# A change to a kernel

A Trainium2 kernel in Tile. Each change is traced through the code before it is run; then its result is given, and at the end why.

## The inputs

From the reference program:

~~~python
kernel_name = 'mk_seq_preln_d1_jaxref_r4_3aadac'
_drawn_inputs = setup_inputs
def setup_inputs(seed: int=0):
    np.random.seed(seed)
    _w = jnp.asarray
    def _L0_attn_setup():
        import jax, jax.numpy as jnp
        import numpy as np
        B, S, D = (4, 256, 512)
        H, G = (16, 2)
        HD = D // H
        def rotate_half(x):
            x1, x2 = (x[..., :x.shape[-1] // 2], x[..., x.shape[-1] // 2:])
            return jnp.concatenate([-x2, x1], axis=-1)
        key = jax.random.key(seed)
        ks = jax.random.split(key, 9)
        scale = 0.02
        return {'x': jax.random.normal(ks[0], (B, S, D), jnp.float32), 'wq': jax.random.normal(ks[1], (D, D), jnp.float32) * scale, 'bq': jnp.zeros((D,), jnp.float32), 'wk': jax.random.normal(ks[2], (D, G * HD), jnp.float32) * scale, 'bk': jnp.zeros((G * HD,), jnp.float32), 'wv': jax.random.normal(ks[3], (D, G * HD), jnp.float32) * scale, 'bv': jnp.zeros((G * HD,), jnp.float32), 'wo': jax.random.normal(ks[4], (D, D), jnp.float32) * scale, 'bo': jnp.zeros((D,), jnp.float32)}
    _L0_attn_in = _L0_attn_setup()
    def _L0_ffn_setup():
        import jax, jax.numpy as jnp
        import numpy as np
        E4M3_MAX = 448.0
        def _quant_e4m3(t):
            amax = jnp.max(jnp.abs(t)).astype(jnp.float32)
            scale = jnp.maximum(amax / E4M3_MAX, 1e-12)
            fp8 = (t.astype(jnp.float32) / scale).astype(jnp.float8_e4m3fn)
            return (fp8, scale)
        def _scaled_mm(a_fp8, b_fp8, sa, sb):
            acc = jnp.matmul(a_fp8.astype(jnp.float32), b_fp8.astype(jnp.float32))
            return (acc * (sa * sb)).astype(jnp.bfloat16)
        key = jax.random.key(seed)
        k1, k2 = jax.random.split(key)
        x = jax.random.normal(k1, (4, 512, 512), dtype=jnp.bfloat16)
        weight = (jax.random.normal(k2, (512, 512), dtype=jnp.bfloat16) * 0.02).astype(jnp.bfloat16)
        return {'x': x, 'weight': weight}
    _L0_ffn_in = _L0_ffn_setup()
    _d = {'L0_attn_x': _L0_attn_in['x'], 'L0_attn_wq': _L0_attn_in['wq'], 'L0_attn_bq': _L0_attn_in['bq'], 'L0_attn_wk': _L0_attn_in['wk'], 'L0_attn_bk': _L0_attn_in['bk'], 'L0_attn_wv': _L0_attn_in['wv'], 'L0_attn_bv': _L0_attn_in['bv'], 'L0_attn_wo': _L0_attn_in['wo'], 'L0_attn_bo': _L0_attn_in['bo'], 'L0_ffn_weight': _L0_ffn_in['weight']}
    _x0 = _d['L0_attn_x']
    _d['L0_attn_x'] = jax.random.normal(jax.random.fold_in(jax.random.key(seed), 1), (2, 2048, 512), dtype=_x0.dtype)
    del _x0
    return _d
def setup_inputs(seed=0):
    import zlib
    import numpy as np
    out = dict(_drawn_inputs(seed))
    spreads = {'L0_attn_bq': (0.0, 0.8),
     'L0_attn_bk': (0.0, 0.8),
     'L0_attn_bv': (0.0, 0.1),
     'L0_attn_bo': (0.0, 0.1)}
    factors = {'L0_attn_wq': 8.0, 'L0_attn_wk': 8.0, 'L0_attn_wv': 8.0}
    for name, (base, spread) in spreads.items():
        noise = np.random.default_rng([zlib.crc32(name.encode()), seed]).standard_normal(out[name].shape)
        drawn = base * np.exp(spread * noise) if base else spread * noise
        out[name] = jnp.asarray(drawn.astype(out[name].dtype))
    for name, factor in factors.items():
        out[name] = (out[name] * factor).astype(out[name].dtype)
    return out
~~~

## The kernel

This version passes the check below. Lines that stand in the diff are not repeated here, as marked.

~~~python
from contextlib import ExitStack
import concourse.bass as bass
import concourse.tile as tile
from concourse import bass_isa, mybir
from concourse._compat import with_exitstack
from concourse.masks import make_identity
F32 = mybir.dt.float32
F32R = mybir.dt.float32r
BF16 = mybir.dt.bfloat16
U32 = mybir.dt.uint32
AF = mybir.ActivationFunctionType
ALU = mybir.AluOpType
AX = mybir.AxisListType
P = 128
HEADS = 16
GROUPS = 2
HD = 32
TB = 512
NT = TB // P
EPS = 1e-5
E4M3_MAX = 448.0
@with_exitstack
def preln_attn_fp8_ffn_kernel(
    ctx: ExitStack,
    tc: tile.TileContext,
    x: bass.AP,
    wq: bass.AP,
    bq: bass.AP,
    wk: bass.AP,
    bk: bass.AP,
    wv: bass.AP,
    bv: bass.AP,
    wo: bass.AP,
    bo: bass.AP,
    w_ffn: bass.AP,
    cos_t: bass.AP,
    sin_t: bass.AP,
    rot_t: bass.AP,
    out: bass.AP,
):
    nc = tc.nc
    B, S, D = x.shape
    NB = S // TB
    NTS = S // P
    NKB = S // TB
    DC = D // P
    NBLK = B * NB
    QUADS = HEADS // 4
    KD = GROUPS * HD
    SCALE = 1.0 / HD
# ... lines 51 to 66 stand in the diff
    dram = ctx.enter_context(tc.tile_pool(name="dram", bufs=1, space=bass.MemoryType.DRAM))
    ps_t = ctx.enter_context(tc.tile_pool(name="ps_t", bufs=1, space=bass.MemoryType.PSUM))
    ps_s = ctx.enter_context(tc.tile_pool(name="ps_s", bufs=2, space=bass.MemoryType.PSUM))
    ps_av = ctx.enter_context(tc.tile_pool(name="ps_av", bufs=1, space=bass.MemoryType.PSUM))
    ps_work = ctx.enter_context(tc.tile_pool(name="ps_work", bufs=1, space=bass.MemoryType.PSUM))
    def t2(name, dtype=F32):
        return w2.tile([P, TB], dtype, tag="w2", name=name)
    spread = [0]
    def bank(name, dtype=F32):
        shape = [P, TB * 4 // mybir.dt.size(dtype)] if dtype != F32 else [P, TB]
        if attending[0]:
            return ps_work.tile(shape, dtype, tag="work", name=name)
        if name[:2] in ("pk", "pq"):
            pool, tag = (ps_av, "av") if name[1] == "k" else (ps_work, "work")
            return pool.tile(shape, dtype, tag=tag, name=name)
        spread[0] += 1
        return ps_t.tile(shape, dtype, tag="EO"[spread[0] % 2], name=name)
    x_in = x.rearrange("b (n t p) d -> (b n) p t d", t=NT, p=P)
    y_out = out.rearrange("b (n t p) d -> (b n) p t d", t=NT, p=P)
    def load_x(n, name):
        t = xpool.tile([P, NT, D], F32, tag="x", name=f"x_{name}_{n}")
        nc.sync.dma_start(t, x_in[n])
        return t
    x_kv = {0: load_x(0, "kv")}
    wkv_sb = const.tile([P, DC, 2 * KD], F32, tag="wkv", name="wkv_sb")
    nc.scalar.dma_start(wkv_sb[:, :, :KD], wk.rearrange("(c p) n -> p c n", p=P))
    nc.scalar.dma_start(wkv_sb[:, :, KD:], wv.rearrange("(c p) n -> p c n", p=P))
    bkv_sb = const.tile([2 * KD, 1], F32, tag="bkv", name="bkv_sb")
    bq_sb = const.tile([P, DC], F32, tag="bq", name="bq_sb")
    with nc.allow_non_contiguous_dma(reason="biases onto partitions"):
        nc.scalar.dma_start(bkv_sb[:KD], bk.rearrange("(p o) -> p o", o=1))
        nc.scalar.dma_start(bkv_sb[KD:], bv.rearrange("(p o) -> p o", o=1))
    rot_sb = const.tile([P, P], F32, tag="rot", name="rot_sb")
    nc.scalar.dma_start(rot_sb, rot_t)
    attending = [False]
    def load_tables(n):
        blk = n % NB
        if attending[0]:
            csb = cs.tile([P, 2, TB], F32, tag="cs", name=f"cs_{n}")
        else:
            csb = papool.tile([P, 2, TB], F32, tag="pa", name=f"cs_{n}")
        nc.sync.dma_start(csb[:, 0, :], cos_t[:, blk * TB : (blk + 1) * TB])
        nc.sync.dma_start(csb[:, 1, :], sin_t[:, blk * TB : (blk + 1) * TB])
        return csb
    tables = {0: load_tables(0)}
    x_kv[1] = load_x(1, "kv")
    wq_sb = const.tile([P, DC, D], F32, tag="wq", name="wq_sb")
    nc.scalar.dma_start(wq_sb, wq.rearrange("(c p) n -> p c n", p=P))
    with nc.allow_non_contiguous_dma(reason="biases onto partitions"):
        nc.scalar.dma_start(bq_sb, bq.rearrange("(c p) -> p c", p=P))
    tables[1] = load_tables(1)
    x_kv[2] = load_x(2, "kv")
    wo_sb = const.tile([P, DC, D], F32, tag="wo", name="wo_sb")
    bo_sb = const.tile([P, D], F32, tag="bo", name="bo_sb")
    ident = const.tile([P, P], F32, tag="ident", name="ident")
    make_identity(nc, ident)
    ident_bf = const.tile([P, P], BF16, tag="ident_bf", name="ident_bf")
    nc.vector.tensor_copy(ident_bf, ident)
    neg_half = const.tile([P, NT], F32, tag="neg_half", name="neg_half")
    nc.gpsimd.memset(neg_half, -0.5)
    ones = const.tile([P, HD], F32, tag="ones", name="ones")
    nc.gpsimd.memset(ones, 1.0)
    sel = const.tile([P, 4, P], F32R, tag="sel", name="sel")
    nc.gpsimd.memset(sel.bitcast(F32), 0.0)
    for j in range(4):
        nc.gpsimd.memset(sel[j * HD : j * HD + 2, j, :].bitcast(F32), -1.0)
    mrow = const.tile([P, HB], F32R, tag="mrow", name="mrow")
    nc.gpsimd.memset(mrow.bitcast(F32), 0.0)
    def layernorm_stats(src, mean, rstd, name, tiles=range(NT)):
# ... lines 136 to 145 stand in the diff
        nc.vector.tensor_copy(mean[:, at], mv[:, at, 0])
        nc.gpsimd.tensor_tensor(rstd[:, at], var[:, at], neg_half[:, at], ALU.pow)
    def quantized_scale(amax, scale, inv, name):
        across = bank(f"across_{name}")
        nc.tensor.transpose(across[:1, :P], amax, ident)
        whole = small.tile([1, 1], F32, tag="whole", name=f"whole_{name}")
        nc.vector.tensor_reduce(whole, across[:1, :P], AX.X, ALU.max)
        down = bank(f"down_{name}")
        nc.tensor.matmul(down[:, :1], sel[:1, 0, :].bitcast(F32), whole, start=True, stop=True)
        nc.vector.tensor_scalar(scale, down[:, :1], -1.0 / E4M3_MAX, 1e-12, ALU.mult, ALU.max)
        nc.vector.reciprocal(inv, scale)
    def round_e4m3(dst, v, magic):
        nc.vector.tensor_scalar(
# ... lines 159 to 164 stand in the diff
        hi = t2(f"hi_{name}", F32R)
        lo = t2(f"lo_{name}", F32R)
        nc.scalar.copy(hi[:rows], src)
        nc.gpsimd.tensor_tensor(lo[:rows], src, hi[:rows].bitcast(F32), ALU.subtract)
        return hi, lo
    mean1 = const.tile([P, NBLK, NT], F32, tag="mean1", name="mean1")
    rstd1 = const.tile([P, NBLK, NT], F32, tag="rstd1", name="rstd1")
    def normalized(n, xt, xnT, name):
        def normalize(i):
            if attending[0]:
                xn = t2(f"xn_{name}_{i}")
            else:
                xn = ppool.tile([P, 2, TB], F32, tag="p", name=f"xn_{name}_{i}")[:, 0, :]
            nc.vector.tensor_scalar(
                xn,
                xt[:, i, :],
                mean1[:, n, i : i + 1],
                rstd1[:, n, i : i + 1],
                ALU.subtract,
# ... lines 184 to 209 stand in the diff
    def rope(dst, q, u, rows, csb):
        nc.gpsimd.tensor_tensor(q[:rows], q[:rows], csb[:rows, 0, :], ALU.mult)
        nc.gpsimd.tensor_tensor(dst, u[:rows], q[:rows], ALU.add)
    stacked = {
        what: keys.tile([P, GROUPS, S], F32R, tag=what, name=what) for what in ("kS", "dkS")
    }
    halves_far = {
        (what, b): dram.tile([KD, 2, S], F32, tag=f"{what}_far_{b}", name=f"{what}_far_{b}")
        for what in ("kS", "dkS")
        for b in range(B)
    }
    vX = {}
    kx = const.tile([KD, BACK + TB], F32, tag="kx", name="kx")
    def stack(dst, src):
        for r, part in enumerate(src):
            nc.sync.dma_start(dst(slice(r * HD, (r + 1) * HD)).bitcast(F32), part)
    def fetch_keys(what, b, g):
        far = halves_far[what, b]
        stack(
            lambda rows: stacked[what][rows, g, :],
            [far[g * HD : (g + 1) * HD, h, :] for h in (0, 0, 1, 1)],
        )
    xnT_far = {
        n: dram.tile([P, DC, TB], F32, tag=f"xnT_far_{n}", name=f"xnT_far_{n}")
        for n in range(1, NBLK)
    }
    def load_xnT(n):
        t = xpool.tile([P, DC, TB], F32, tag="x", name=f"xnT_q_{n}")
        nc.sync.dma_start(t, xnT_far[n])
        return t
# ... lines 240 to 246 stand in the diff
        if b not in vX:
            vX[b] = wide.tile([P, NTS, GROUPS, HD], F32, tag="vX", name=f"vX_{b}", bufs=2)
        pk = bank(f"pk_{n}")
        yield from product(pk, lambda c: wkv_sb[:, c, :], lambda c: xnT[:, c, :])
        if blk == 0:
            nc.gpsimd.memset(kx[:, :BACK], 0.0)
        else:
# ... lines 254 to 262 stand in the diff
        nc.scalar.copy(
            vX[b][:, blk * NT : (blk + 1) * NT, :, :].rearrange("p i g d -> p i (g d)"),
# ... lines 265 to 273 stand in the diff
                src = t2(f"dk_{n}")[:KD]
                nc.gpsimd.tensor_tensor(src, kx[:, BACK:], kx[:, :TB], ALU.subtract)
            far = halves_far[what, b]
            for h, part in enumerate(halves(src, KD, f"{what}_{n}")):
                nc.sync.dma_start(far[:, h, cols], part[:KD].bitcast(F32))
            if b == 0:
                far = far.rearrange("(g d) h t -> d h g t", g=GROUPS)
                stack(
# ... lines 282 to 288 stand in the diff
        for m in range(QUADS):
            pq = bank(f"pq_{n}_{m}")
            yield from product(
                pq, lambda c, m=m: wq_sb[:, c, m * P : (m + 1) * P], lambda c: xnT[:, c, :]
# ... lines 293 to 302 stand in the diff
    def stack_queries(k):
        n, quad = quads[k]
        hi, lo = halves(q_raw.pop((n, quad)), P, f"q_{n}_{quad}")
        qst[k] = wide.tile([P, 4, TB], F32R, tag="qst", name=f"qst_{k}", bufs=2)
        far = dram.tile([P, 2, TB], F32, tag=f"q_far_{k % 2}", name=f"q_far_{k}")
        for h, part in enumerate((hi, lo)):
            nc.sync.dma_start(far[:, h, :], part.bitcast(F32))
        far = far.rearrange("(j d) h t -> d h j t", j=4)
        stack(lambda rows: qst[k][rows, :, :], [far[:, h, :, :] for h in (0, 1, 0, 1)])
    def batch(k):
        return quads[k][0] // NB
    def group(k):
        return quads[k][1] // (QUADS // GROUPS)
    def scores_for_maxima():
        for u, (k, half) in enumerate(units):
            part = small.tile([P, HT, 4, NKB], F32, tag="part", name=f"part_{u}", bufs=3)
            order = [(i, kb) for i in range(HT) for kb in range(NKB)]
            for i, kb in order if u else sorted(order, key=lambda at: at[1]):
                for j in range(4):
                    s = ps_s.tile([P, TB], F32, tag="s", name=f"s_{u}_{i}_{kb}_{j}")
                    at = (half * HT + i) * P
                    nc.tensor.matmul(
                        s,
                        qst[k][:, j, at : at + P],
                        stacked["kS"][:, group(k), kb * TB : (kb + 1) * TB],
                        start=True,
                        stop=True,
                    )
                    nc.vector.tensor_reduce(part[:, i, j, kb : kb + 1], s, AX.X, ALU.max)
                    if j == 1:
                        yield u
                if (i, kb) == (HT - 1, NKB - 1):
                    mview = mrow.rearrange("p (i j r) -> p i j r", i=HT, j=4)
                    mx = small.tile([P, HT, 4], F32, tag="mx", name=f"mx_{u}")
                    nc.vector.tensor_reduce(mx, part, AX.X, ALU.max)
                    nc.scalar.copy(mview[:, :, :, 0], mx)
                    nc.gpsimd.tensor_tensor(
                        mview[:, :, :, 1], mx, mview[:, :, :, 0].bitcast(F32), ALU.subtract
                    )
                yield u
    maxima = {}
    def gather_maxima(u):
        tp = ps_s.tile([P, TB], F32, tag="s", name=f"mtp_{u}")
        for i in range(HT):
            nc.tensor.transpose(
                tp[:, i * P : (i + 1) * P], mrow[:, i * P : (i + 1) * P].bitcast(F32), ident
            )
        mT = wide.tile([P, HB], F32R, tag="mT", name=f"mT_{u}")
        nc.scalar.copy(mT, tp[:, :HB])
        maxima[u] = mT
    mean2 = const.tile([P, NBLK, NT], F32, tag="mean2", name="mean2")
    rstd2 = const.tile([P, NBLK, NT], F32, tag="rstd2", name="rstd2")
    amax2 = const.tile([P, NBLK * NT], F32, tag="amax2", name="amax2")
    y_far = [
        dram.tile([P, NT, D], F32, tag=f"y_far_{n}", name=f"y_far_{n}") for n in range(NBLK - 2)
    ]
    y_near = {}
    def add_bias(xt, i):
        nc.gpsimd.tensor_tensor(xt[:, i, :], xt[:, i, :], bo_sb, ALU.add)
    def add_output(n, xt, attn, i, dims=range(DC)):
        po = bank(f"po_{n}_{i}_{dims[0]}")
        yield from product(
            po,
            lambda c: attn[:, dims[c], i * P : (i + 1) * P],
# ... lines 367 to 380 stand in the diff
                xt[:, i, :],
                mean2[:, n, i : i + 1],
                rstd2[:, n, i : i + 1],
# ... lines 384 to 393 stand in the diff
            yield from add_output(n, xt, attn, i)
        if n < len(y_far):
# ... lines 396 to 402 stand in the diff
            fetch_y(2, wide, "q", bufs=2)
            fetch_y(3, wide, "attn", bufs=2)
    def finish_most(n, xt, attn):
        for i in range(NT):
            add_bias(xt, i)
            yield from add_output(n, xt, attn, i, range(DC - 1))
    def finish_rest(n, xt, attn, half):
# ... lines 410 to 416 stand in the diff
        nc.sync.dma_start(y_near[n], y_far[n])
    w_scale = const.tile([P, 1], F32, tag="w_scale", name="w_scale")
    wT = const.tile([P, DC, D], BF16, tag="wT", name="wT")
    def prepare_weight(w_all):
# ... lines 421 to 447 stand in the diff
    def wide_block(tag, name, bufs=1):
        return wide.tile([P, DC, TB], F32, tag=tag, name=name, bufs=bufs)
    def together(*runs):
        live = list(runs)
        while live:
            for steps, n in list(live):
                for _ in range(n):
                    if next(steps, "end") == "end":
                        live.remove((steps, n))
                        break
    def first(steps, n):
        for _ in range(n):
# ... lines 460 to 467 stand in the diff
        xnT = {
            0: wide_block("xnT", "xnT_kv_0"),
            1: wide_block("attn", "xnT_kv_1", 2),
            2: wide_block("attn", "xnT_kv_2", 2),
        }
# ... lines 473 to 510 stand in the diff
        n, quad = quads[k]
# ... lines 512 to 529 stand in the diff
                y_near[m] = stacked[what][:, 0, :].bitcast(F32).rearrange(
                    "p (i d) -> p i d", i=NT
                )
                nc.sync.dma_start(y_near[m], y_far[m])
        if half == 0:
            if k + 1 < len(quads) and k + 1 not in qst:
                while quads[k + 1] not in q_raw:
                    work()
                stack_queries(k + 1)
            b = batch(k)
            if b + 1 < B and n == (b + 1) * NB - 1:
                if quad == 2:
                    fetch_keys("kS", b + 1, 0)
                    fetch_keys("dkS", b + 1, 0)
# ... lines 544 to 575 stand in the diff
                nc.tensor.matmul(
                    avs[j * HD : (j + 1) * HD, 0, :],
                    vX[batch(k)][:, kc, group(k), :],
                    p[:, j, :],
                    start=(kc == 0),
                    stop=(kc == NTS - 1),
# ... lines 582 to 595 stand in the diff
    def add_pair(u, kc, a, b):
# ... lines 597 to 613 stand in the diff
        for u, (k, half) in enumerate(units):
            n, quad = quads[k]
            if half == 0 and quad == 0:
                attn_of[n] = wide.tile(
                    [P, QUADS, TB], F32, tag="attn", name=f"attn_{n}", bufs=2
                )
            enqueue(u)
            banks = [
# ... lines 622 to 673 stand in the diff
    x_inv = small.tile([P, 1], F32, tag="x_inv", name="x_inv")
    quantized_scale(xmax, x_scale, x_inv, "x")
    times = const.tile([P, NBLK, NT], F32, tag="times", name="times")
    nc.vector.tensor_scalar(times, rstd2, x_inv, None, ALU.mult)
    plus = const.tile([P, NBLK, NT], F32, tag="plus", name="plus")
    nc.vector.scalar_tensor_tensor(plus, mean2, -1.0, times, ALU.mult, ALU.mult)
    y_scale = small.tile([P, 1], F32, tag="y_scale", name="y_scale")
    nc.vector.tensor_tensor(y_scale, x_scale, w_scale, ALU.mult)
    for n in range(NBLK):
        yt = y_near[n]
        for half in range(NT // 2):
            v = ppool.tile([P, 2, D], F32, tag="p", name=f"v8_{n}_{half}")
            magic = ppool.tile([P, 2, D], F32, tag="p", name=f"magic_{n}_{half}")
            xq = papool.tile([P, 2, D], BF16, tag="pa", name=f"xq_{n}_{half}")
            for h in range(2):
                i = 2 * half + h
                nc.scalar.activation(
                    v[:, h, :],
                    yt[:, i, :],
                    AF.Identity,
# ... lines 694 to 700 stand in the diff
                for c in range(DC):
                    nc.tensor.transpose(tp[:, c, :], xq[:, h, c * P : (c + 1) * P], ident_bf)
                xqT = w2.tile([P, DC, P], BF16, tag="w2", name=f"xqT_{n}_{i}")
                nc.scalar.copy(xqT, tp)
                py = ps_t.tile([P, D], F32, tag="EO"[i % 2], name=f"py_{n}_{i}")
                for c in range(DC):
                    nc.tensor.matmul(
                        py, xqT[:, c, :], wT[:, c, :], start=(c == 0), stop=(c == DC - 1)
                    )
                y = w2.tile([P, D], BF16, tag="w2", name=f"y_{n}_{i}")
                nc.scalar.activation(y, py, AF.Copy, scale=y_scale)
                nc.vector.tensor_tensor(v[:, h, :], yt[:, i, :], y, ALU.add)
            some = slice(2 * half, 2 * half + 2)
            nc.sync.dma_start(y_out[n][:, some, :], v)
_INS = [
    "L0_attn_x",
    "L0_attn_wq",
    "L0_attn_bq",
    "L0_attn_wk",
    "L0_attn_bk",
    "L0_attn_wv",
    "L0_attn_bv",
    "L0_attn_wo",
    "L0_attn_bo",
    "L0_ffn_weight",
]
_OUTS = [((2, 2048, 512), "float32")]
def _tables(seq):
    import numpy as np
    exponent = np.arange(0, HD, 2, dtype=np.float32) / np.float32(HD)
    inv_freq = np.float32(1.0) / np.power(np.float64(2500), exponent).astype(np.float32)
    freqs = np.outer(inv_freq, np.arange(seq, dtype=np.float32)).astype(np.float32)
    freqs = np.tile(freqs, (P // (HD // 2), 1))
    rot = np.zeros((P, P), np.float32)
    for m in range(P):
        lower = m % HD < HD // 2
        rot[m + HD // 2 if lower else m - HD // 2, m] = -1.0 if lower else 1.0
    return {"cos": np.cos(freqs), "sin": np.sin(freqs), "rot": rot}
def kernel(**inputs):
    import numpy as _np
    import concourse.bacc as _bacc
    import concourse.tile as _tile
    from concourse import mybir as _mybir
    from concourse.bass_utils import run_bass_kernel_spmd as _run
    nc = _bacc.Bacc("TRN2", target_bir_lowering=False, num_devices=1)
    arrays, args = {}, []
    given = {name: inputs[name] for name in _INS}
    given.update(_tables(inputs["L0_attn_x"].shape[1]))
    for name, a in given.items():
        a = _np.ascontiguousarray(a)
        arrays[f"in_{name}_dram"] = a
        args.append(nc.dram_tensor(f"in_{name}_dram", a.shape, _mybir.dt.from_np(a.dtype), kind="ExternalInput").ap())
    for i, (shape, dtype) in enumerate(_OUTS):
        dt = _mybir.dt.from_np(_np.dtype(dtype))
        args.append(nc.dram_tensor(f"out_{i}_dram", shape, dt, kind="ExternalOutput").ap())
    with _tile.TileContext(nc) as tc:
        preln_attn_fp8_ffn_kernel(tc, *args)
    r = _run(nc, [arrays], core_ids=[0])
    return r.results[0]["out_0_dram"]
~~~

## The check

Each version is built for the chip and then run in the instruction-level simulator with its race detector on. The run must end, and the outputs must be finite and agree with the reference within bounds. A version can fail by a data race, a semaphore race, a deadlock, NaN or inf, wrong values, a read of memory that it has not written, or a refusal by the build. The simulator fills memory that was never written with NaN and refuses most reads of bytes that still belong to an earlier tile. Tile gives a tile its slot at its first write; tiles of one tag take their slots in the order in which the code first writes them, while other ready work may be reordered; a deadlock over slots is found when the kernel is built. The race detector takes semaphore waits and drains, with what follows from them, as order. Queue order serves between TensorE's matmuls and transposes, except in the row-tile case below; on another engine it does not order a compute instruction's write after an earlier compute instruction's read, whatever the distance. It also counts as data races, when nothing orders them, two engines on one PSUM bank and 32-partition quadrant, reads included; two matmuls from different row tiles of one tiling mode into one bank and quadrant; and two Pool instructions in which different Q7 cores both read or both write the same 16 partitions, the cores being counted from each operand's start partition. A wait on an engine's compute instruction covers its earlier compute instructions. Most reads of SBUF or PSUM bytes last written under another tensor's name are refused, padding included.

## Change 1, to the kernel above

~~~diff
--- before.py
+++ after.py
@@ -51,16 +51,17 @@
     HB = 256
     HT = HB // P
     HALVES = TB // HB
-    ROUND = 2
+    ROUND = 4
     ROUNDS = NTS // ROUND
     LEAD = 4
+    ON_PE, ON_DVE, OTHER = "PE", "DVE", "other"
     BACK = HB
     const = ctx.enter_context(tc.tile_pool(name="const", bufs=1))
     xpool = ctx.enter_context(tc.tile_pool(name="x", bufs=3))
     keys = ctx.enter_context(tc.tile_pool(name="keys", bufs=1))
     wide = ctx.enter_context(tc.tile_pool(name="wide", bufs=1))
-    ppool = ctx.enter_context(tc.tile_pool(name="p", bufs=6))
-    papool = ctx.enter_context(tc.tile_pool(name="pa", bufs=3))
+    ppool = ctx.enter_context(tc.tile_pool(name="p", bufs=5))
+    papool = ctx.enter_context(tc.tile_pool(name="pa", bufs=4))
     w2 = ctx.enter_context(tc.tile_pool(name="w2", bufs=6))
     cs = ctx.enter_context(tc.tile_pool(name="cs", bufs=1))
     small = ctx.enter_context(tc.tile_pool(name="small", bufs=4))
@@ -136,10 +137,9 @@
         stats = small.tile([P, NT, 6], F32, tag="stats", name=f"stats_{name}")
         mv = small.tile([P, NT, 2], F32, tag="mv", name=f"mv_{name}")
         for i in tiles:
+            yield ON_DVE
             nc.vector.bn_stats(stats[:, i, :], src[:, i, :])
             nc.vector.bn_aggr(mv[:, i, :], stats[:, i, :])
-            if i % 2:
-                yield
         at = slice(tiles[0], tiles[-1] + 1)
         var = small.tile([P, NT], F32, tag="var", name=f"var_{name}")
         nc.vector.tensor_scalar(var[:, at], mv[:, at, 1], EPS, None, ALU.add)
@@ -159,6 +159,7 @@
             magic.bitcast(U32), v.bitcast(U32), 0x7F800000, None, ALU.bitwise_and
         )
         nc.vector.tensor_scalar(magic, magic, 2.0**-6, 1.5 * 2.0**20, ALU.max, ALU.mult)
+        yield ON_DVE
         nc.vector.tensor_tensor(v, v, magic, ALU.add)
         nc.vector.tensor_tensor(dst, v, magic, ALU.subtract)
     def halves(src, rows, name):
@@ -184,26 +185,30 @@
                 ALU.mult,
             )
             return xn
-        xn = normalize(0)
-        yield
-        for i in range(NT):
-            ahead = normalize(i + 1) if i + 1 < NT else None
-            tp = bank(f"tp_{name}_{i}")
-            for c in range(DC):
-                nc.tensor.transpose(tp[:, c * P : (c + 1) * P], xn[:, c * P : (c + 1) * P], ident)
-            nc.scalar.copy(
-                xnT[:, :, i * P : (i + 1) * P], tp.rearrange("p (c t) -> p c t", c=DC)
-            )
-            xn = ahead
-            yield
+        for i in range(0, NT, 2):
+            xn = {}
+            for h in (i, i + 1):
+                yield ON_DVE
+                xn[h] = normalize(h)
+            for h in (i, i + 1):
+                yield ON_PE
+                tp = bank(f"tp_{name}_{h}")
+                for c in range(DC):
+                    nc.tensor.transpose(
+                        tp[:, c * P : (c + 1) * P], xn[h][:, c * P : (c + 1) * P], ident
+                    )
+                nc.scalar.copy(
+                    xnT[:, :, h * P : (h + 1) * P], tp.rearrange("p (c t) -> p c t", c=DC)
+                )
     def product(dst, lhs, rhs, chunks=DC):
         for c in range(chunks):
+            yield ON_PE
             nc.tensor.matmul(dst, lhs(c), rhs(c), start=(c == 0), stop=(c == chunks - 1))
-            if c < chunks - 1:
-                yield
     def rotated(q, csb, name):
+        yield ON_PE
         r = bank(f"r_{name}")
         nc.tensor.matmul(r, rot_sb, q, start=True, stop=True)
+        yield ON_DVE
         u = t2(f"u_{name}")
         nc.vector.tensor_tensor(u, r, csb[:, 1, :], ALU.mult)
         return u
@@ -240,7 +245,6 @@
     def project_kv(n, xt, xnT, csb):
         b, blk = divmod(n, NB)
         yield from layernorm_stats(xt, mean1[:, n, :], rstd1[:, n, :], f"1_{n}")
-        yield
         yield from normalized(n, xt, xnT, f"kv_{n}")
         if n > 0:
             nc.sync.dma_start(xnT_far[n], xnT)
@@ -254,9 +258,8 @@
             nc.gpsimd.tensor_copy(kx[:, :BACK], kx[:, TB:])
         kv = t2(f"kv_{n}")
         nc.scalar.activation(kv, pk, AF.Identity, bias=bkv_sb)
-        yield
-        u = rotated(kv, csb, f"k_{n}")
-        yield
+        u = yield from rotated(kv, csb, f"k_{n}")
+        yield ON_PE
         tv = bank(f"tv_{n}")
         for i in range(NT):
             nc.tensor.transpose(tv[:, i * P : (i + 1) * P], kv[:, i * P : (i + 1) * P], ident)
@@ -265,9 +268,9 @@
             tv.rearrange("p (i k) -> p i k", i=NT)[:, :, KD:],
         )
         rope(kx[:, BACK:], kv, u, KD, csb)
-        yield
         cols = slice(blk * TB, (blk + 1) * TB)
         for what in ("kS", "dkS"):
+            yield OTHER
             if what == "kS":
                 src = kx[:, BACK:]
             else:
@@ -282,7 +285,6 @@
                     lambda rows: stacked[what][rows, :, cols],
                     [far[:, h, :, cols] for h in (0, 0, 1, 1)],
                 )
-            yield
     q_raw = {}
     def project_q(n, xnT, csb):
         q = wide.tile([P, QUADS, TB], F32, tag="q", name=f"q_{n}", bufs=2)
@@ -293,10 +295,9 @@
             )
             raw = t2(f"q_{n}_{m}")
             nc.scalar.activation(raw, pq, AF.Identity, bias=bq_sb[:, m : m + 1])
-            yield
-            rope(q[:, m, :], raw, rotated(raw, csb, f"q_{n}_{m}"), P, csb)
+            u = yield from rotated(raw, csb, f"q_{n}_{m}")
+            rope(q[:, m, :], raw, u, P, csb)
             q_raw[n, m] = q[:, m, :]
-            yield
     quads = [(n, quad) for n in range(NBLK) for quad in range(QUADS)]
     units = [(k, half) for k in range(len(quads)) for half in range(HALVES)]
     qst = {}
@@ -367,14 +368,14 @@
             lambda c: wo_sb[:, dims[c], :],
             len(dims),
         )
+        yield ON_DVE
         nc.vector.tensor_tensor(xt[:, i, :], po, xt[:, i, :], ALU.add)
-        yield
     def second_norm(n, xt, tiles=range(NT)):
         yield from layernorm_stats(
             xt, mean2[:, n, :], rstd2[:, n, :], f"2_{n}_{tiles[0]}", tiles
         )
-        yield
         for i in tiles:
+            yield ON_DVE
             t = t2(f"xn2_{n}_{i}")
             nc.vector.tensor_scalar(
                 t,
@@ -384,10 +385,10 @@
                 ALU.subtract,
                 ALU.mult,
             )
+            yield ON_DVE
             nc.vector.tensor_reduce(
                 amax2[:, n * NT + i : n * NT + i + 1], t, AX.X, ALU.max, apply_absolute_value=True
             )
-            yield
     def finish_block(n, xt, attn):
         for i in range(NT):
             add_bias(xt, i)
@@ -396,7 +397,7 @@
             nc.sync.dma_start(y_far[n], xt)
         else:
             y_near[n] = xt
-        yield from second_norm(n, xt)
+        beside.append(Job(ending(second_norm(n, xt), f"res_{n}")))
         if n == NBLK - 2:
             fetch_y(0, xpool, "x")
             fetch_y(1, wide, "xnT")
@@ -410,7 +411,7 @@
         tiles = range(half * HT, (half + 1) * HT)
         for i in tiles:
             yield from add_output(n, xt, attn, i, range(DC - 1, DC))
-        yield from second_norm(n, xt, tiles)
+        beside.append(Job(second_norm(n, xt, tiles)))
         y_near[n] = xt
     def fetch_y(n, pool, tag, **more):
         y_near[n] = pool.tile([P, NT, D], F32, tag=tag, name=f"y_{n}", **more)
@@ -421,27 +422,25 @@
         w = [w_all[:, o, :] for o in range(DC)]
         wmax = small.tile([P, DC], F32, tag="wmax", name="wmax")
         for o in range(DC):
+            yield ON_DVE
             nc.vector.tensor_reduce(
                 wmax[:, o : o + 1], w[o], AX.X, ALU.max, apply_absolute_value=True
             )
-            yield
         wmax1 = small.tile([P, 1], F32, tag="wmax1", name="wmax1")
         nc.vector.tensor_reduce(wmax1, wmax, AX.X, ALU.max)
         inv = const.tile([P, 1], F32, tag="winv", name="winv")
         quantized_scale(wmax1, w_scale, inv, "w")
-        yield
         for o in range(DC):
+            yield ON_DVE
             v = t2(f"w_scaled_{o}")
             nc.vector.tensor_scalar(v, w[o], inv, None, ALU.mult)
             magic = t2(f"w_magic_{o}")
-            round_e4m3(w[o], v, magic)
-            yield
-            yield
+            yield from round_e4m3(w[o], v, magic)
+            yield ON_PE
             tp = ps_work.tile([P, DC, P], BF16, tag="work", name=f"wtp_{o}")
             for c in range(DC):
                 nc.tensor.transpose(tp[:, c, :], w[o][:, c * P : (c + 1) * P], ident_bf)
             nc.scalar.copy(wT[:, :, o * P : (o + 1) * P], tp)
-            yield
     def run(steps):
         for _ in steps:
             pass
@@ -460,8 +459,9 @@
             if next(steps, "end") == "end":
                 return
             yield
-    FRONT = 2 + 1 + 1 + NT
+    FRONT = 1 + 3 * NT
     MIDDLE = DC + 1
+    QUERIES = DC + 2
     scores = scores_for_maxima()
     PART = HT * 2
     with tc.manual_schedule():
@@ -473,38 +473,65 @@
         kv = {n: project_kv(n, x_kv[n], xnT[n], tables[n]) for n in (0, 1)}
         q0 = project_q(0, xnT[0], tables[0])
         run(first(kv[0], FRONT))
-        together((kv[0], 1), (first(kv[1], FRONT), 1))
+        together((kv[0], 1), (first(kv[1], FRONT), 2))
         x_kv[3] = load_x(3, "kv")
         kv[2] = project_kv(2, x_kv[2], xnT[2], load_tables(2))
-        queries = first(q0, MIDDLE + 1)
-        together((kv[1], 1), (queries, 1), (first(kv[2], FRONT), 1))
+        queries = first(q0, 1 + QUERIES)
+        together((kv[1], 1), (queries, 1), (first(kv[2], FRONT), 2))
         assert (0, 0) in q_raw
         stack_queries(0)
         nc.sync.dma_start(wo_sb, wo.rearrange("(c p) n -> p c n", p=P))
         nc.sync.dma_start(bo_sb, bo.partition_broadcast(P))
-        queries = first(q0, MIDDLE + 1)
+        queries = first(q0, QUERIES)
         together((kv[2], 1), (queries, 1))
         kv[3] = project_kv(3, x_kv[3], wide_block("q", "xnT_kv_3", 2), load_tables(3))
-        together((first(kv[3], FRONT), 1), (first(scores, PART), 1))
+        together((first(kv[3], FRONT), 2), (first(scores, PART), 1))
         together((first(kv[3], MIDDLE), 1), (first(scores, PART), 1))
         together((kv[3], 1), (first(scores, PART), 1))
         run(first(scores, PART))
         gather_maxima(0)
     attending[0] = True
-    queue = [q0]
+    class Job:
+        def __init__(self, steps, kind=None):
+            self.steps = steps
+            self.kind = kind or next(steps)
+        def step(self):
+            self.kind = next(self.steps, None)
+    queue = [Job(q0, ON_PE)]
+    beside = []
+    finishing = []
     attn_of = {}
     def work():
-        while queue:
-            try:
-                next(queue[0])
-                return
-            except StopIteration:
-                queue.pop(0)
+        queue[0].step()
+        if queue[0].kind is None:
+            queue.pop(0)
+    def fill(kind, pieces=1):
+        for _ in range(pieces):
+            for jobs in (finishing, queue, beside):
+                if jobs and jobs[0].kind in (kind, OTHER):
+                    jobs[0].step()
+                    if jobs[0].kind is None:
+                        jobs.pop(0)
+                    break
     x_res = {}
+    x_taken, x_done = [], set()
+    def advance():
+        for jobs in (queue, beside):
+            if jobs:
+                jobs[0].step()
+                if jobs[0].kind is None:
+                    jobs.pop(0)
+    def take_x(name):
+        while len(x_taken) >= 3 and x_taken[-3] not in x_done:
+            advance()
+        x_taken.append(name)
+    def ending(steps, name):
+        yield from steps
+        x_done.add(name)
     def later(project, n, x, *makes):
+        yield OTHER
         made = [make() for make in makes]
         csb = load_tables(n)
-        yield
         yield from project(n, x, *made, csb)
     def enqueue(u):
         k, half = units[u]
@@ -512,18 +539,24 @@
         if half == 0 and quad == 0:
             if NB + n < NBLK:
                 m = NB + n
-                queue.append(
-                    later(project_kv, m, load_x(m, "kv"), lambda m=m: wide_block("xnT", f"xnT_kv_{m}"))
-                )
+                take_x(f"kv_{m}")
+                make = lambda m=m: wide_block("xnT", f"xnT_kv_{m}")
+                steps = later(project_kv, m, load_x(m, "kv"), make)
+                queue.append(Job(ending(steps, f"kv_{m}")))
             if n + 1 < NBLK:
-                queue.append(later(project_q, n + 1, load_xnT(n + 1)))
+                take_x(f"q_{n + 1}")
+                steps = later(project_q, n + 1, load_xnT(n + 1))
+                queue.append(Job(ending(steps, f"q_{n + 1}")))
             if n > 0:
+                take_x(f"res_{n - 1}")
                 x_res[n - 1] = load_x(n - 1, "res")
             if n == NB:
+                take_x("w")
                 w_all = xpool.tile([P, DC, D], BF16, tag="x", name="w_ffn")
                 nc.sync.dma_start(w_all, w_ffn.rearrange("(c p) k -> p c k", p=P))
-                queue.append(prepare_weight(w_all))
+                queue.append(Job(ending(prepare_weight(w_all), "w")))
             if n == NBLK - 1:
+                take_x(f"res_{n}")
                 x_res[n] = load_x(n, "res")
         if n == NBLK - 1 and quad == 3 and half == 0:
             for m, what in ((4, "kS"), (5, "dkS")):
@@ -544,32 +577,26 @@
             if b > 0 and n == b * NB and quad == 0:
                 fetch_keys("kS", b, 1)
                 fetch_keys("dkS", b, 1)
-    finishing = []
     def finish_heads(u, avs):
         k, half = units[u]
         n, quad = quads[k]
         both = w2.tile([P, 2, HB], F32, tag="w2", name=f"both_{u}")
         nc.scalar.copy(both, avs)
-        yield
         for c in range(HB // P):
+            yield ON_DVE
             piece = both[:, 1, c * P : (c + 1) * P]
             nc.vector.reciprocal(piece, piece)
-            yield
         nc.gpsimd.tensor_tensor(
             attn_of[n][:, quad, half * HB : (half + 1) * HB], both[:, 0, :], both[:, 1, :], ALU.mult
         )
         if n == NBLK - 1:
             if quad == QUADS - 2 and half == HALVES - 1:
-                queue.append(finish_most(n, x_res[n], attn_of[n]))
+                queue.append(Job(finish_most(n, x_res[n], attn_of[n])))
             elif quad == QUADS - 1:
-                queue.append(finish_rest(n, x_res[n], attn_of[n], half))
+                queue.append(Job(finish_rest(n, x_res[n], attn_of[n], half)))
         elif quad == QUADS - 1 and half == HALVES - 1:
-            queue.append(finish_block(n, x_res.pop(n), attn_of.pop(n)))
-    def step_finishing():
-        for f in list(finishing):
-            if next(f, "end") == "end":
-                finishing.remove(f)
-    def columns(u, chunks, probs, pairs, avs):
+            queue.append(Job(finish_block(n, x_res.pop(n), attn_of.pop(n))))
+    def columns(u, chunks, probs, sums, avs):
         k, half = units[u]
         for kc, p in zip(chunks, probs):
             for j in range(4):
@@ -582,14 +609,14 @@
                     tile_position=(0, j * HD),
                     skip_group_check=True,
                 )
-        for i, pa in enumerate(pairs):
+        for i, pa in enumerate(sums):
             for j in range(4):
                 nc.tensor.matmul(
                     avs[j * HD : (j + 1) * HD, 1, :],
                     ones,
                     pa[:, j, :],
                     start=False,
-                    stop=(chunks[-1] == NTS - 1 and i == len(pairs) - 1),
+                    stop=(chunks[-1] == NTS - 1 and i == len(sums) - 1),
                     tile_position=(0, j * HD),
                     skip_group_check=True,
                 )
@@ -597,17 +624,30 @@
         pa = papool.tile([P, 4, HB], F32, tag="pa", name=f"pa_{u}_{kc}")
         nc.gpsimd.tensor_tensor(pa, a, b, ALU.add)
         return pa
-    def close_round(before):
-        u, r, chunks, probs, pairs = before
-        if r == 0:
-            avs_of[u] = ps_av.tile([P, 2, HB], F32, tag="av", name=f"avs_{u}")
-        columns(u, chunks, probs, pairs, avs_of[u])
-        if r == ROUNDS - 1:
-            f = finish_heads(u, avs_of.pop(u))
-            next(f)
-            finishing.append(f)
-    avs_of = {}
-    before = None
+    def probabilities(u, T, kc):
+        k, half = units[u]
+        if kc < 2:
+            for j in range(4):
+                nc.tensor.matmul(
+                    T[:, j, :],
+                    sel[:, j, :],
+                    maxima[u],
+                    start=(j % 2 == 0),
+                    stop=True,
+                    skip_group_check=True,
+                )
+        for j in range(0, 4, 2):
+            nc.tensor.matmul(
+                T[:, j : j + 2, :],
+                stacked["dkS"][:, group(k), kc * P : (kc + 1) * P],
+                qst[k][:, j : j + 2, half * HB : (half + 1) * HB],
+                start=False,
+                stop=True,
+                skip_group_check=True,
+            )
+        p = ppool.tile([P, 4, HB], F32, tag="p", name=f"p_{u}_{kc}")
+        nc.scalar.activation(p, T, AF.Exp, scale=SCALE)
+        return p
     with tc.manual_schedule():
         for _ in range(LEAD):
             next(scores)
@@ -622,52 +662,40 @@
                 ps_t.tile([P, 4, HB], F32, tag="EO"[parity], name=f"T_{u}_{parity}")
                 for parity in range(2)
             ]
+            far_sum = None
             for r in range(ROUNDS):
                 chunks = list(range(r * ROUND, (r + 1) * ROUND))
-                probs = []
+                last = r == ROUNDS - 1
                 next(scores, None)
-                for slot, kc in enumerate(chunks):
-                    T = banks[kc % 2]
-                    if kc < 2:
-                        for j in range(4):
-                            nc.tensor.matmul(
-                                T[:, j, :],
-                                sel[:, j, :],
-                                maxima[u],
-                                start=(j % 2 == 0),
-                                stop=True,
-                                skip_group_check=True,
-                            )
-                    for j in range(0, 4, 2):
-                        nc.tensor.matmul(
-                            T[:, j : j + 2, :],
-                            stacked["dkS"][:, group(k), kc * P : (kc + 1) * P],
-                            qst[k][:, j : j + 2, half * HB : (half + 1) * HB],
-                            start=False,
-                            stop=True,
-                            skip_group_check=True,
-                        )
-                    p = ppool.tile([P, 4, HB], F32, tag="p", name=f"p_{u}_{kc}")
-                    nc.scalar.activation(p, T, AF.Exp, scale=SCALE)
-                    probs.append(p)
-                    if slot == 0:
-                        step_finishing()
-                        work()
-                pairs = [add_pair(u, r, *probs)]
-                if r == ROUNDS - 1 and u + 1 < len(units):
+                probs = [probabilities(u, banks[kc % 2], kc) for kc in chunks[:2]]
+                pair = add_pair(u, chunks[0], *probs)
+                next(scores, None)
+                if last and u + 1 < len(units):
                     gather_maxima(u + 1)
+                if r > 0:
+                    fill(ON_PE)
+                probs.append(probabilities(u, banks[0], chunks[2]))
                 next(scores, None)
-                if (n < NB and r % 4 == 1) or u >= len(units) - 2:
-                    work()
-                if before is not None:
-                    close_round(before)
-                before = (u, r, chunks, probs, pairs)
-        close_round(before)
+                probs.append(probabilities(u, banks[1], chunks[3]))
+                if last:
+                    sums = [far_sum, pair, *probs[2:]]
+                else:
+                    sums = [far_sum] if r > 0 else []
+                    far_sum = add_pair(u, chunks[2], *probs[2:])
+                    nc.gpsimd.dma_start(out=far_sum, in_=pair, accum_op=ALU.add)
+                fill(ON_PE)
+                next(scores, None)
+                fill(ON_DVE, 2)
+                if r == 0:
+                    avs = ps_av.tile([P, 2, HB], F32, tag="av", name=f"avs_{u}")
+                columns(u, chunks, probs, sums, avs)
+            finishing.append(Job(finish_heads(u, avs)))
         attending[0] = False
-        while finishing:
-            step_finishing()
-        while queue:
-            work()
+        for jobs in (finishing, queue, beside):
+            while jobs:
+                jobs[0].step()
+                if jobs[0].kind is None:
+                    jobs.pop(0)
     xmax = small.tile([P, 1], F32, tag="xmax", name="xmax")
     nc.vector.tensor_reduce(xmax, amax2, AX.X, ALU.max)
     x_scale = small.tile([P, 1], F32, tag="x_scale", name="x_scale")
@@ -694,7 +722,7 @@
                     bias=plus[:, n, i : i + 1],
                     scale=times[:, n, i : i + 1],
                 )
-            round_e4m3(xq, v, magic)
+            run(round_e4m3(xq, v, magic))
             for h in range(2):
                 i = 2 * half + h
                 tp = ps_s.tile([P, DC, P], BF16, tag="s", name=f"xtp_{n}_{i}")
~~~

### Trace

1. Inventory, in diff order.
 - ROUND 2→4. Tag "p" goes 6→5 slots and tag "pa" 3→4.
 - Statistics, `round_e4m3`, `normalized`, `product` and `rotated` yield a kind before a piece of work. `rotated` now yields between the matmul into `r` and the read of `r`.
 - `project_kv`, `project_q`, `add_output` and `second_norm` get new yields.
 - `second_norm` moves to `beside`.
 - FRONT becomes 13, QUERIES 6, and the fronts run two steps a turn.
 - `Job`, `fill`, `take_x` and `advance` are new and touch the three "x" slots.
 - `close_round` goes. `probabilities` holds the T code, and `columns` runs in its own round.
 - A Pool DMA accumulates `pair` into `far_sum`.
 - The drain loop and the final `run(round_e4m3(...))` change.

2. Space. A "p" tile is 4·256·4 = 4096 bytes and so is a "pa" tile. One slot moves from one pool to the other, so the total is unchanged.

3. Do the denominators cover all 16 chunks?
 - r=0: `sums` is empty and far_sum0 = (2+3)+(0+1).
 - r=1: `sums` is far_sum0, captured before the name is rebound.
 - r=2: far_sum1.
 - r=3: `[far_sum, pair, *probs[2:]]`, that is far_sum2, 12+13, 14 and 15.
 Each chunk counts once. Each operand is fp32 [P,4,HB], and `pa[:, j, :]` fits `ones`.

4. PSUM bits in `avs`. The r=0 value matmul with `start=(kc == 0)` clears the bank in quadrant j. Column half 1 is first written in r=1 with start=False, finds clear bits and overwrites. By the Trainium skill's PSUM page a matmul without first_mm overwrites where the bit is clear, so the later first write is sound. `avs` for u+1 has its first write after `nc.scalar.copy(both, avs)`, which the `Job` constructor runs by `next(steps)`.

5. Is `nc.gpsimd.dma_start(out=far_sum, in_=pair, accum_op=ALU.add)` legal and ordered? The DMA page ties accumulation to the Pool queue, which is used, and both sides are fp32 SBUF of one shape. That page also warns that an accumulate beside another access of its bytes loses data. The Pool add that writes `far_sum` comes earlier in the code and the matmul reads come a round later. Both are tile dependencies, for which Tile makes the waits. No destination element repeats.

6. Slots of "p" and "pa" in attention. A round makes p0..p3 and `columns` reads all four before the next round's, so 4 of 5 are live. "pa" holds the old far_sum, `pair` and the new far_sum: three. At the start tables[0] still serves q0 and holds the fourth slot, while tables 1 to 3 are finished. Three remain, enough.

7. T banks. chunks[2] is even and uses banks[0]; chunks[3] uses banks[1]. The dkS difference spans BACK = 256 columns, two chunks, so each bank's recurrence holds. `if kc < 2` seeds both banks.

8. Are scores ready at `gather_maxima(u + 1)`? A unit yields HT·NKB·2 = 16 times. Unit 0 takes 4·PART = 16. Then LEAD = 4 are ahead, each unit runs four per round, and in the last round the gather follows two: 4+12+2 = 18 ≥ 16. The next `mrow` write comes at step 32, after the gather. Unit u+2's queries are first read at step 17, and for half 0 the enqueue has stacked them.

9. Are batch 1's keys stored before `fetch_keys("kS", b + 1, 0)` at n=3, quad 2? kv_7 is queued at n=3, unit 0. `take_x("res_2")` has forced res_1 done, so the backlog is gone. A round offers P, P, D, D; r=0 offers one P, and its D pieces go to `finishing`. kv_7 needs O, six D, PP, DD, PP, four P, P, D, P, O, O. That ends by the third unit, round 2, at the latest. The fetch is in the fifth unit. It holds, with more than a unit to spare.

10. "x" slots. Taking item i needs item i-3 done, so at most two others live. `advance` makes progress, since the owed job is in `queue` or `beside`. The exception is `fetch_y(0, xpool, "x")` at the end of finish_block(6), which has no `take_x`. Then res_6 and res_7 are live and res_5 must be free, but its `second_norm` is now in `beside`. In n=6, q_7 ends in unit 3, finish_block(5) in unit 5, round 3. The 12 D pieces then take one, six and five, by unit 7. finish_block(6) is only queued at n=7, so res_5 is released in time.

11. "attn" and "q" slots. attn_7 is first written in n=7, after finish_block(5). q_{n+1} starts after q_{n-1} was wholly stacked. "w2": across yields a queue job holds two, `beside` one, `both` one, and `stack_queries` adds two: six of six.

12. Prologue banks: `r` in E/O is now held over a yield.
 - Turn t of the second `together` runs kv[1] step 13+t, queries step t and kv[2] steps 2t-1, 2t.
 - Turn 5: r_k takes one tag X, kv[2] step 9 takes Y.
 - Turn 6: `u` reads r_k, r_q takes X, kv[2] step 12 takes Y.
 - Turn 7: kv[1] step 20 takes `tv` on X, and only then does queries step 7 emit the vector read of r_q.
 So `tv` waits for a reader written later in the code.

13. Is that a cycle? The read of r_q is on VectorE and needs the r_q matmul, already before `tv` on TensorE, its table, and a free w2 slot. Live w2 tiles are kv_1, u_k and raw, so a slot is free. Nothing in it needs `tv`. With engines kept in their own orders it proceeds, then frees X. Only a builder that holds all engines to one total order inside `manual_schedule` would stop here. The first `together` (r_k turn 5, one tp, read turn 6) and the third (r_k X, r_q Y, both read in turn 6) have no such crossing.

14. The drain empties finishing, then queue, then beside, so jobs that append to a later list are still served. amax2 is complete before `xmax`. `run(round_e4m3(...))` exhausts the generator, so xq is written.

15. Weighing. No value, race or space fault stands. The remaining doubt is the bank order of step 12, a slot wait that forms no dependency cycle. The riskiest new access is the accumulate into `far_sum`, closed by its tile dependencies and by `sums = [far_sum] if r > 0 else []`, read a round later. The forecast is a pass, with a build-time deadlock as the main alternative.

Verdict before the run: it passes the check (chance of passing: 66 in 100).

### Result

The version passed the check.

## Why change 1 passed

A near version deadlocked:

~~~text
DeadlockException: Deadlock detected!
Tile x_res_1_5806 (needed by I-5807, InstDMACopy from kernel.py::89) is waiting for a slot of tag 'x' of pool 'x' (bufs=3); all of that tag's slots are held by x_kv_6_5802, x_res_0_3264, xnT_q_3_5804.
Tile p_16_9_5979 (needed by I-5980, InstActivation from kernel.py::628) is waiting for a slot of tag 'p' of pool 'p' (bufs=5); all of that tag's slots are held by p_16_4_5906, p_16_5_5910, p_16_6_5923, p_16_7_5933, p_16_8_5975.
If the tiles on a line above must be live at the same time, raise bufs= for their tag or give some of them another tag.
  line 763, in kernel: with _tile.TileContext(nc) as tc:
~~~

From that version to this one:

~~~diff
--- before.py
+++ after.py
@@ -398,5 +398,5 @@
         else:
             y_near[n] = xt
-        beside.append(Job(second_norm(n, xt)))
+        beside.append(Job(ending(second_norm(n, xt), f"res_{n}")))
         if n == NBLK - 2:
             fetch_y(0, xpool, "x")
@@ -515,4 +515,18 @@
                     break
     x_res = {}
+    x_taken, x_done = [], set()
+    def advance():
+        for jobs in (queue, beside):
+            if jobs:
+                jobs[0].step()
+                if jobs[0].kind is None:
+                    jobs.pop(0)
+    def take_x(name):
+        while len(x_taken) >= 3 and x_taken[-3] not in x_done:
+            advance()
+        x_taken.append(name)
+    def ending(steps, name):
+        yield from steps
+        x_done.add(name)
     def later(project, n, x, *makes):
         yield OTHER
@@ -526,15 +540,22 @@
             if NB + n < NBLK:
                 m = NB + n
+                take_x(f"kv_{m}")
                 make = lambda m=m: wide_block("xnT", f"xnT_kv_{m}")
-                queue.append(Job(later(project_kv, m, load_x(m, "kv"), make)))
+                steps = later(project_kv, m, load_x(m, "kv"), make)
+                queue.append(Job(ending(steps, f"kv_{m}")))
             if n + 1 < NBLK:
-                queue.append(Job(later(project_q, n + 1, load_xnT(n + 1))))
+                take_x(f"q_{n + 1}")
+                steps = later(project_q, n + 1, load_xnT(n + 1))
+                queue.append(Job(ending(steps, f"q_{n + 1}")))
             if n > 0:
+                take_x(f"res_{n - 1}")
                 x_res[n - 1] = load_x(n - 1, "res")
             if n == NB:
+                take_x("w")
                 w_all = xpool.tile([P, DC, D], BF16, tag="x", name="w_ffn")
                 nc.sync.dma_start(w_all, w_ffn.rearrange("(c p) k -> p c k", p=P))
-                queue.append(Job(prepare_weight(w_all)))
+                queue.append(Job(ending(prepare_weight(w_all), "w")))
             if n == NBLK - 1:
+                take_x(f"res_{n}")
                 x_res[n] = load_x(n, "res")
         if n == NBLK - 1 and quad == 3 and half == 0:
~~~

The weak place is tag `x`, with three slots. `finish_block` no longer runs `second_norm` itself but puts it in `beside`, which `fill` serves only after `finishing` and `queue`. The last reads of x_res_0 can therefore be emitted very late.

The near version shows the result. At n = 2 (unit 16, eight units per block) it loads x_kv_6, xnT_q_3 and x_res_1, and the message lists the first two plus x_res_0 as holders. x_res_1 waits for reads of x_res_0 that the code emits only later. The wait on p_16_9, with p_16_4 to p_16_8 held, is likely the other end of the cycle, through work queued behind the blocked sync load; the message does not name that pair.

Here `take_x("res_1")` finds `x_taken[-3]` equal to "res_0". `while len(x_taken) >= 3 and x_taken[-3] not in x_done:` steps `queue` and `beside` until `ending(second_norm(n, xt), f"res_{n}")` has added that name. The readers of the tile three back are thus emitted before the next load. The rule, from code and message: with three slots, a tile's first write must not precede, in the emitted order, the last use of the tile three before it when the two tiles between still hold their slots and the work in between depends on that write.

The trace in hindsight. Step 10 decided the case: "Taking item i needs item i-3 done" matches `x_taken[-3]`. It also covered the untracked `fetch_y(0, xpool, "x")`. The 12 D pieces of `second_norm` recount as four statistics and eight for the tiles. It did not trace n = 2, where the near version fails. The slot counts of step 6, the 18 against 16 of step 8 and the kv_7 sequence of step 9 recount correctly.

Step 12's crossing, where `tv` waits for a reader emitted later in the same turn, was left open in step 13 on builder behaviour. The pass settles it: that order builds. What the chip does with the accumulating DMA of step 5 is not run.

To carry over. When a tile's last readers move into a lower-priority deferred job, list the tiles of its tag in first-write order and check that the readers of the tile `bufs` places back are emitted before each new load, including loads outside the bookkeeping.
